# A change to a kernel

A Trainium2 kernel in raw Bass. Each change is traced through the code before it is run; then its result is given, and at the end why.

## The inputs

The reference program's inputs, by name, type and shape:

~~~text
x: float32 [8, 256, 256]
ctx_1024: float32 [8, 77, 256]
mask_Bx1xSxS2_ff1: float32 [8, 1, 256, 77]
g_xattn: float32 [1]
g_ffn: float32 [1]
L0_xattn_wq_w: float32 [256, 256]
L0_xattn_wq_b: float32 [256]
L0_xattn_wk_w: float32 [256, 256]
L0_xattn_wk_b: float32 [256]
L0_xattn_wv_w: float32 [256, 256]
L0_xattn_wv_b: float32 [256]
L0_xattn_wo_w: float32 [256, 256]
L0_xattn_wo_b: float32 [256]
L0_ffn_router_w: float32 [256, 4]
L0_ffn_router_b: float32 [4]
L0_ffn_w1: float32 [4, 256, 1024]
L0_ffn_w3: float32 [4, 256, 1024]
L0_ffn_w2: float32 [4, 1024, 256]
~~~

## The kernel

This version passes the check below. Parts that the changes do not touch are left out, as marked.

~~~python
from contextlib import ExitStack
import numpy as np
import concourse.bass as bass
from concourse import mybir
from concourse.alu_op_type import AluOpType as ALU
ACT = mybir.ActivationFunctionType
F32 = mybir.dt.float32
F32R = mybir.dt.float32r
AX = mybir.AxisListType
P = 128
B, SQ, D = 8, 256, 256
SK = 77
H, DH = 16, 16
E, F = 4, 1024
T = B * SQ
NT = T // P
QT = SQ // P
DC = D // P
HG = H // DC
GK = HG * SK
BK = 4 * SK
NC = -(-GK // P)
ROWS = [min(P, GK - c * P) for c in range(NC)]
HEAD0 = [c * P // SK for c in range(NC)]
VH = DH + 1
WIDTH = [((c * P + ROWS[c] - 1) // SK - HEAD0[c] + 1) * VH for c in range(NC)]
VC = max(WIDTH)
NS = 2 * QT
FC = F // P
TC = 512
NTC = T // TC
WN = (2 * DC * F + FC * D)
PW = 512
NPC = WN // PW
EARLY = NPC - B
MASKED = 1e9
EPS = 1e-5
def constants():
    row = np.arange(NC * P)
    ident = np.eye(P, dtype=np.float32)
    head_rows = (np.arange(P)[:, None] // DH == np.arange(HG)[None]).astype(np.float32)
    owner = np.zeros((P, NC, VC), np.float32)
    for c in range(NC):
        rows, cols = c * P + np.arange(ROWS[c])[:, None], HEAD0[c] * VH + np.arange(WIDTH[c])[None]
        owner[:ROWS[c], c, :WIDTH[c]] = rows // SK == cols // VH
    spread = (row[None] % SK == np.arange(SK)[:, None]).astype(np.float32)
    tie = (np.arange(E)[None, :] < np.arange(E)[:, None]).astype(np.float32).reshape(1, E * E)
    tie = np.repeat(tie, P, 0)
    return {"ident": ident, "head_rows": head_rows, "owner": owner.reshape(P, NC * VC), "spread": spread, "tie": tie}
def flamingo_block(nc, x, ctx_in, mask, g_xattn, g_ffn, wq, bq, wk, bk, wv, bv, wo, bo,
                   rw, rb, w1, w3, w2, ident_in, head_rows_in, owner_in, spread_in, tie_in, out):
    with ExitStack() as keep:
        def sb(name, shape, dt=F32, stack=keep):
            return stack.enter_context(nc.sbuf_tensor(name, shape, dt))
        def sem(name):
            return keep.enter_context(nc.semaphore(name))
# ... lines 57 to 68 left out
        att = ExitStack()
        maskt = sb("maskt", [P, NT, SK], stack=att)
        ctxs = stage[0:SK].rearrange("p i n -> p (i n)").rearrange("p (b d) -> p b d", b=B)
        ctxT = sb("ctxT", [P, DC, B * SK], stack=att)
        kT = sb("kT", [P, DC, B * SK], stack=att)
        vals = sb("vals", [SK, B, H * VH], stack=att)
        wqs = sb("wqs", [P, DC, D], stack=att)
        wks = sb("wks", [P, DC, D], stack=att)
# ... lines 77 to 83 left out
        ident = sb("ident", [P, P], stack=att)
        head_rows = sb("head_rows", [P, HG], stack=att)
        owner = sb("owner", [P, NC, VC], stack=att)
        spread = sb("spread", [SK, NC * P], stack=att)
        half = sb("half", [P, NT], stack=att)
        stats1 = sb("stats1", [P, NT, 6], stack=att)
# ... lines 90 to 94 left out
        mv = sb("mv", [P, QT, 2], stack=att)
        vareps = sb("vareps", [P, QT], stack=att)
        rstd = sb("rstd", [P, QT], stack=att)
        xn = sb("xn", [P, QT, D], stack=att)
        xn2 = sb("xn2", [P, QT, D], stack=att)
        xnT = sb("xnT", [P, DC, SQ], stack=att)
        xn2T = sb("xn2T", [P, DC, SQ], stack=att)
        qT = sb("qT", [P, DC, SQ], stack=att)
        kblock = sb("kblock", [P, DC, HG, SK], stack=att)
        vblock = sb("vblock", [P, NC, B, DC, VC], stack=att)
        score = sb("score", [P, NS, HG, SK], stack=att)
        zero_at = sb("zero_at", [P, HG, SK], stack=att)
        lowest = sb("lowest", [P, 2, HG], stack=att)
        prob = sb("prob", [P, 2, HG * SK], stack=att)
        probT = sb("probT", [P, 2, NC, P], stack=att)
        rden = sb("rden", [P, HG], stack=att)
        av = sb("av", [P, 2, HG, VH], stack=att)
        ctxn = sb("ctxn", [P, QT, H, DH], stack=att)
        ctxnT = sb("ctxnT", [P, DC, SQ], stack=att)
        ps_scores = [att.enter_context(nc.psum_tensor(f"ps_scores{i}", [P, 2, 512], F32)) for i in range(2)]
        ps_probT = att.enter_context(nc.psum_tensor("ps_probT", [P, 2, 512], F32))
        ps_av = att.enter_context(nc.psum_tensor("ps_av", [P, HG, VH], F32))
        ps_misc = att.enter_context(nc.psum_tensor("ps_misc", [P, 512], F32))
        ld_first = sem("ld_first")
        ld_ctx = sem("ld_ctx")
# ... lines 120 to 129 left out
        stat2_step, aggr2_step, stat2_done, rstd2_done, norm2_done = sem("stat2_step"), sem("aggr2_step"), sem("stat2_done"), sem("rstd2_done"), sem("norm2_done")
        xT_done, xT_copied = sem("xT_done"), sem("xT_copied")
        q_done, q_copied = sem("q_done"), sem("q_copied")
        kblock_done = sem("kblock_done")
        vspread_done, vblock_done = sem("vspread_done"), sem("vblock_done")
        ctxT_done, ctxT_copied = sem("ctxT_done"), sem("ctxT_copied")
        biased = sem("biased")
        scores_done, masked, soft_step, shifted, lowered = sem("scores_done"), sem("masked"), sem("soft_step"), sem("shifted"), sem("lowered")
        exp_done, turned, turned_copied = sem("exp_done"), sem("turned"), sem("turned_copied")
        av_done, rden_done, av_copied, ctx_done = sem("av_done"), sem("rden_done"), sem("av_copied"), sem("ctx_done")
# ... lines 140 to 147 left out
        def piece(e, k):
            m, q = divmod(k, 4)
            if m < 2:
                c, h = divmod(q, 2)
                return (w1, w3)[m][e:e + 1, c * P:(c + 1) * P, h * PW:(h + 1) * PW].rearrange("o p n -> p o n")
            return w2[e, 2 * q * P:2 * (q + 1) * P, :].rearrange("(c p) n -> p c n", p=P)
        def load_piece(eng, e, k, place):
            src = piece(e, k)
            eng.dma_start(stage[:, place].rearrange("p (c n) -> p c n", c=src.shape[1]), src).then_inc(staged[place], 16)
        def wide(ap, n):
            return ap.unsqueeze(1).to_broadcast([ap.shape[0], n, ap.shape[1]])
        with nc.Block() as block:
            @block.sync
            def _(sp):
# ... lines 162 to 174 left out
                sp.wait_ge(ctx_turned, DC)
                for k in range(EARLY):
                    load_piece(sp, 0, k, k)
                for b in range(B):
                    sp.wait_ge(w_lo_done[0], b + 1)
                    load_piece(sp, 0, EARLY + b, 0)
            @block.scalar
            def _(act):
# ... lines 183 to 188 left out
                for dst, src in ((bvs[:], bv), (bos[:], bo), (rbias[:], rb), (gate_in[:, 0:1], g_xattn), (gate_in[:, 1:2], g_ffn)):
                    act.dma_start(dst, src.unsqueeze(0).to_broadcast([P, src.shape[0]])).then_inc(ld_ctx, 16)
                act.dma_start(tie[:], tie_in.rearrange("p (i j) -> p i j", i=E)).then_inc(ld_ctx, 16)
                act.wait_ge(ld_ctx, LD_CTX)
                act.activation(tanh_g[:], gate_in[:], ACT.Tanh).then_inc(tanh_done, 1)
                def norm(b):
                    if isinstance(b, int) and b < 2:
                        act.wait_ge(mean_off_done, b + 1)
                    if not (isinstance(b, int) and b == 0):
                        act.wait_ge(xT_done, b)
                    for t in range(QT):
                        act.activation(xn[:, t], xall[:, bass.ds(b * QT + t, 1), :].rearrange("p o d -> p (o d)"), ACT.Identity,
                                       bias=mean_off[:, bass.ds(b * QT + t, 1)], scale=rstd1[:, bass.ds(b * QT + t, 1)]).then_inc(norm_done, 1)
                norm(0)
                for g in range(DC):
                    act.wait_ge(keys_done, g + 1)
                    act.activation(kT[:, g, :].rearrange("p (h n) -> p h n", h=2), ps_scores[g][:, :, 0:4 * SK],
                                   ACT.Identity, bias=bks[:, g:g + 1]).then_inc(keys_copied, 1)
                def xT_copy(b):
                    act.wait_ge(xT_done, b + 1)
                    act.copy(xnT[:].rearrange("p c n -> p (c n)"), ps_misc[:]).then_inc(xT_copied, 1)
                def q_copy(b):
                    act.wait_ge(q_done, b + 1)
                    act.activation(qT[:, 0, :], ps_misc[:, 0:SQ], ACT.Identity, bias=bqs[:, 0:1]).then_inc(q_copied, 1)
                    act.activation(qT[:, 1, :], ps_misc[:, SQ:], ACT.Identity, bias=bqs[:, 1:2]).then_inc(q_copied, 1)
                def exponent(b, s, first):
                    n = NS * b + s
                    act.wait_ge(lowered, n + 1)
                    if not (first and s < 2):
                        act.wait_ge(turned, n - 1)
                    act.activation(prob[:, s % 2], score[:, s].rearrange("p h k -> p (h k)"), ACT.Exp, scale=-1.0).then_inc(exp_done, 1)
                def probT_copy(b, s, first):
                    n = NS * b + s
                    act.wait_ge(turned, n + 1)
                    if not (first and s < 2):
                        act.wait_ge(av_done, n - 1)
                    act.copy(probT[:, s % 2, 0:4], ps_probT[:, 0, :].rearrange("p (c n) -> p c n", c=4)).then_inc(turned_copied, 1)
                    act.copy(probT[0:ROWS[4], s % 2, 4], ps_probT[0:ROWS[4], 1, 0:P]).then_inc(turned_copied, 1)
                def av_copy(b, s, first):
                    n = NS * b + s
                    act.wait_ge(av_done, n + 1)
                    if not (first and s < 2):
                        act.wait_ge(ctx_done, n - 1)
                    act.copy(av[:, s % 2], ps_av[:]).then_inc(av_copied, 1)
                def ctxT_copy(b):
                    act.wait_ge(ctxT_done, b + 1)
                    act.copy(ctxnT[:].rearrange("p c n -> p (c n)"), ps_misc[:]).then_inc(ctxT_copied, 1)
                def body(b, first=False, last=False):
                    if not last:
                        norm(b + 1)
                    if not first:
                        av_copy(b - 1, 2, False)
                        probT_copy(b - 1, 3, False)
                    if not last:
                        xT_copy(b + 1)
                    exponent(b, 0, first)
                    if not first:
                        av_copy(b - 1, 3, False)
                    probT_copy(b, 0, first)
                    if not first:
                        ctxT_copy(b - 1)
                    exponent(b, 1, first)
                    av_copy(b, 0, first)
                    probT_copy(b, 1, first)
                    exponent(b, 2, first)
                    if not last:
                        q_copy(b + 1)
                    av_copy(b, 1, first)
                    probT_copy(b, 2, first)
                    exponent(b, 3, first)
                    weights_hi(b + EARLY, 0, b + 2)
                def weights_hi(k, place, turn):
                    act.wait_ge(staged[place], 16 * turn)
                    act.copy(wa_hi[:, bass.ds(k * PW, PW)], stage[:, place]).then_inc(w_hi_done[place], 1)
                for k in range(EARLY):
                    weights_hi(k, k, 1)
                xT_copy(0)
                q_copy(0)
                body(0, first=True)
                with act.Fori(1, B - 1) as b:
                    body(b)
                body(B - 1, last=True)
                av_copy(B - 1, 2, False)
                probT_copy(B - 1, 3, False)
                av_copy(B - 1, 3, False)
                ctxT_copy(B - 1)
                for b in range(B):
                    act.wait_ge(x2T_done, b + 1)
                    if b:
                        act.wait_ge(xlo_done, b)
                        act.wait_ge(lg_done, b)
# ... lines 280 to 283 left out
            def _(pool):
                pool.memset(half[:], -0.5).then_inc(cleared, 1)
                pool.memset(vals[:], 1.0).then_inc(cleared, 1)
                def rsqrt(i, t0, t1):
                    pool.wait_ge(stat_done, i + 1)
                    pool.tensor_tensor(rstd1[:, t0:t1], vareps1[:, t0:t1], half[:, t0:t1], ALU.pow).then_inc(rstd_done, 1)
                def rsqrt2(b):
                    pool.wait_ge(stat2_done, b + 1)
                    if b:
                        pool.wait_ge(norm2_done, 2 * b)
                    pool.tensor_tensor(rstd[:], vareps[:], half[:, 0:QT], ALU.pow).then_inc(rstd2_done, 1)
                def keys(b, g):
                    if not (isinstance(b, int) and b == 0):
                        pool.wait_ge(scores_done, NS * (b - 1) + QT * (g + 1))
                    pool.tensor_tensor(kblock[:, g], wide(kT[:, g, bass.ds(b * SK, SK)], HG),
                                       head_rows[:].unsqueeze(2).to_broadcast([P, HG, SK]), ALU.mult).then_inc(kblock_done, 1)
                def bias_add(b):
                    pool.wait_ge(norm_done, 2 * b + 2)
                    pool.tensor_tensor(xall[:, bass.ds(b * QT, QT), :], xall[:, bass.ds(b * QT, QT), :], wide(bos[:], QT),
                                       ALU.add).then_inc(biased, 1)
                def lower(b, s):
                    pool.wait_ge(shifted, NS * b + s + 1)
                    pool.tensor_tensor(score[:, s], score[:, s], lowest[:, s % 2].unsqueeze(2).to_broadcast([P, HG, SK]),
                                       ALU.subtract).then_inc(lowered, 1)
                def body(b, first=False, last=False):
                    lower(b, 0)
                    if not last:
                        keys(b + 1, 0)
                    lower(b, 1)
                    if not last:
                        bias_add(b + 1)
                    lower(b, 2)
                    if not last:
                        keys(b + 1, 1)
                    lower(b, 3)
                    weights_lo(b + EARLY, 0, b + 2)
                def weights_lo(k, place, turn):
                    cols = bass.ds(k * PW, PW)
                    pool.wait_ge(w_hi_done[place], turn)
                    pool.tensor_tensor(wa_lo[:, cols], stage[:, place], wa_hi[:, cols].bitcast(F32), ALU.subtract).then_inc(w_lo_done[place], 1)
                pool.wait_ge(cleared, 1)
                rsqrt(0, 0, QT)
                pool.wait_ge(keys_copied, 2)
                keys(0, 0)
                keys(0, 1)
                pool.wait_ge(tanh_done, 1)
                pool.tensor_scalar(bos[:], bos[:], tanh_g[:, 0:1], 0.0, ALU.mult, ALU.add).then_inc(bo_ready, 1)
                pool.wait_ge(bo_ready, 1)
                bias_add(0)
                rsqrt(1, QT, NT)
                for k in range(EARLY):
                    weights_lo(k, k, 1)
                body(0, first=True)
                with pool.Fori(1, B - 1) as b:
                    body(b)
                body(B - 1, last=True)
                for b in range(B):
                    rsqrt2(b)
            @block.vector
            def _(dve):
                def wait_apart(signal, value):
                    dve.wait_ge(ld_first, 16 * 2)
                    dve.wait_ge(signal, value)
                def stats_of_x(t0, t1):
                    for t in range(t0, t1):
                        dve.bn_stats(stats1[:, t], xall[:, t]).then_inc(stat_step, 1)
                    dve.wait_ge(stat_step, t1)
                    for t in range(t0, t1):
                        dve.bn_aggr(mv1[:, t], stats1[:, t]).then_inc(aggr_step, 1)
                    dve.wait_ge(aggr_step, t1)
                    dve.tensor_scalar(vareps1[:, t0:t1], mv1[:, t0:t1, 1], EPS, None, ALU.add).then_inc(stat_done, 1)
                def off_mean(i, t0, t1):
                    dve.wait_ge(rstd_done, i + 1)
                    dve.scalar_tensor_tensor(out=mean_off[:, t0:t1], in0=mv1[:, t0:t1, 0], scalar=-1.0, in1=rstd1[:, t0:t1],
                                             op0=ALU.mult, op1=ALU.mult).then_inc(mean_off_done, 1)
                def residual(b):
                    dve.wait_ge(wo_done, b + 1)
                    dve.wait_ge(biased, b + 1)
                    dve.scalar_tensor_tensor(out=xall[:, bass.ds(b * QT, QT), :], in0=ps_misc[:].rearrange("p (t d) -> p t d", t=QT),
                                             scalar=tanh_g[:, 0:1], in1=xall[:, bass.ds(b * QT, QT), :],
                                             op0=ALU.mult, op1=ALU.add).then_inc(x2_done, 1)
                def stat2(b):
# ... lines 366 to 374 left out
                    if not (isinstance(b, int) and b == 0):
                        dve.wait_ge(rstd2_done, b)
                    dve.tensor_scalar(vareps[:], mv[:, :, 1], EPS, None, ALU.add).then_inc(stat2_done, 1)
                def norm2(b):
                    dve.wait_ge(rstd2_done, b + 1)
                    if not (isinstance(b, int) and b == 0):
                        dve.wait_ge(x2T_done, b)
                    for t in range(QT):
                        dve.tensor_scalar(xn2[:, t], xall[:, bass.ds(b * QT + t, 1), :].rearrange("p o d -> p (o d)"),
                                          mv[:, t, 0:1], rstd[:, t:t + 1], ALU.subtract, ALU.mult).then_inc(norm2_done, 1)
                def softmax(b, s, first, fill=()):
                    n = NS * b + s
                    t = s % QT
                    sc = score[:, s]
                    fill = list(fill)
                    def between():
                        if fill:
                            fill.pop(0)()
                    dve.wait_ge(scores_done, n + 1)
                    if not first:
                        dve.wait_ge(exp_done, n + 1 - NS)
                    mk = maskt[:, bass.ds(b * QT + t, 1), :].unsqueeze(2).to_broadcast([P, 2, 4, SK])
                    dve.tensor_tensor(sc.rearrange("p (a h) k -> p a h k", a=2), ps_scores[s % 2][:, :, 0:BK].rearrange("p a (h k) -> p a h k", h=4),
                                      mk, ALU.mult).then_inc(masked, 1)
                    between()
                    dve.wait_ge(masked, n + 1)
                    dve.tensor_scalar(zero_at[:], sc, 0.0, MASKED, ALU.is_equal, ALU.mult).then_inc(soft_step, 1)
                    between()
                    dve.wait_ge(soft_step, 2 * n + 1)
                    dve.tensor_tensor(sc, sc, zero_at[:], ALU.add).then_inc(soft_step, 1)
                    between()
                    dve.wait_ge(soft_step, 2 * n + 2)
                    dve.tensor_reduce(lowest[:, s % 2], sc, AX.X, ALU.min).then_inc(shifted, 1)
                    while fill:
                        between()
                def divide(b, s, first):
                    n = NS * b + s
                    dve.wait_ge(av_copied, n + 1)
                    if not (first and s == 0):
                        dve.wait_ge(ctx_done, n)
                    dve.reciprocal(rden[:], av[:, s % 2, :, DH]).then_inc(rden_done, 1)
                def context(b, s, first):
                    n = NS * b + s
                    g, t = s // QT, s % QT
                    dve.wait_ge(rden_done, n + 1)
                    if not first:
                        dve.wait_ge(ctxT_done, b)
                    dve.tensor_tensor(ctxn[:, t, g * HG:(g + 1) * HG, :], av[:, s % 2, :, 0:DH],
                                      rden[:].unsqueeze(2).to_broadcast([P, HG, DH]), ALU.mult).then_inc(ctx_done, 1)
                def finish(b, s, first):
                    return [lambda: divide(b, s, first), lambda: context(b, s, first)]
                def values(c, i):
                    dve.wait_ge(vspread_done, 2 * c + i + 1)
                    n = WIDTH[c]
                    half_b = slice(i * B // 2, (i + 1) * B // 2)
                    dve.tensor_tensor(vblock[0:ROWS[c], c, half_b, :, 0:n].rearrange("p b g n -> p (b g) n"),
                                      ps_scores[c % 2][0:ROWS[c], i, 0:B * n].rearrange("p (a n) -> p a n", n=n),
                                      wide(owner[0:ROWS[c], c, 0:n], B), ALU.mult).then_inc(vblock_done, 1)
                def split2(b):
                    dve.wait_ge(xhi_done, b + 1)
                    dve.tensor_tensor(xt_lo[:, :, b * SQ:(b + 1) * SQ], xn2T[:], xt_hi[:, :, b * SQ:(b + 1) * SQ].bitcast(F32),
                                      ALU.subtract).then_inc(xlo_done, 1)
                def logit(b):
                    dve.wait_ge(lg_done, b + 1)
                    dve.tensor_tensor(logits[:, bass.ds(b * QT, QT), :], ps_scores[b % 2][:, 1, 0:QT * E].rearrange("p (t e) -> p t e", t=QT),
                                      wide(rbias[:], QT), ALU.add).then_inc(lg_copied, 1)
                def body(b, first=False, last=False):
                    softmax(b, 0, first, [lambda: None, lambda: None] + ([] if first else finish(b - 1, 2, False)))
                    softmax(b, 1, first, [] if first else [lambda: None, lambda: None] + finish(b - 1, 3, False))
                    softmax(b, 2, first, [lambda: None, lambda: None] + finish(b, 0, first))
                    softmax(b, 3, first, [lambda: None, lambda: None] + finish(b, 1, first) + ([] if first else [lambda: residual(b - 1)]))
                dve.wait_ge(ld_first, 16 * 2)
                stats_of_x(0, QT)
                for c in range(DC):
                    dve.wait_ge(ctx_turned, c + 1)
                    dve.tensor_copy(ctxT[:, c, :].rearrange("p (h n) -> p h n", h=2), ps_scores[c][:, :, 0:4 * SK]).then_inc(ctx_copied, 1)
                off_mean(0, 0, QT)
                for i in range(2):
                    dve.wait_ge(vals_done, i + 1)
                    if i == 0:
                        dve.wait_ge(cleared, 2)
                    for j in range(4):
                        dve.tensor_tensor(vals[:, 4 * i + j, :].rearrange("p (h n) -> p h n", n=VH)[:, :, 0:DH],
                                          ps_scores[i][0:SK, j // 2, (j % 2) * D:(j % 2 + 1) * D].rearrange("p (h n) -> p h n", n=DH),
                                          bvs[0:SK, :].rearrange("p (h n) -> p h n", n=DH), ALU.add).then_inc(vals_copied, 1)
                for c in range(NC):
                    for i in range(2):
                        values(c, i)
                dve.wait_ge(tanh_done, 1)
                dve.wait_ge(ld_rest, 16 * 5)
                dve.tensor_scalar(maskt[:], maskt[:], -0.25, None, ALU.mult).then_inc(mask_ready, 1)
                stats_of_x(QT, NT)
                dve.wait_ge(mask_ready, 1)
                off_mean(1, QT, NT)
                body(0, first=True)
                with dve.Fori(1, B - 1) as b:
                    body(b)
                body(B - 1, last=True)
                for s in (2, 3):
                    divide(B - 1, s, False)
                    context(B - 1, s, False)
                residual(B - 1)
                for b in range(B):
                    stat2(b)
                    norm2(b)
                    if b:
                        split2(b - 1)
                        logit(b - 1)
                split2(B - 1)
                logit(B - 1)
            @block.tensor
            def _(pe):
                def turn_x(b, first):
                    pe.wait_ge(norm_done, 2 * b + 2)
                    if not (isinstance(b, int) and b == 0):
                        pe.wait_ge(q_copied, 2 * b)
                    if not first:
                        pe.wait_ge(x2_done, b - 2)
                    for c in range(DC):
                        for t in range(QT):
                            mm = pe.transpose(ps_misc[:, c * SQ + t * P:c * SQ + (t + 1) * P], xn[:, t, c * P:(c + 1) * P], ident[:])
                    mm.then_inc(xT_done, 1)
                def project_q(b, first):
                    pe.wait_ge(xT_copied, b + 1)
                    if not first:
                        pe.wait_ge(ctxT_copied, b - 1)
                    for g in range(DC):
                        for c in range(DC):
                            mm = pe.matmul(ps_misc[:, g * SQ:(g + 1) * SQ], wqs[:, c, g * P:(g + 1) * P], xnT[:, c, :],
                                           start=(c == 0), stop=(c == DC - 1))
                    mm.then_inc(q_done, 1)
                def spread_v(c, i):
                    if c >= 2:
                        pe.wait_ge(vblock_done, 2 * (c - 2) + i + 1)
                    for j in range(B // 2):
                        n = WIDTH[c]
                        mm = pe.matmul(ps_scores[c % 2][0:ROWS[c], i, j * 2 * n:(j + 1) * 2 * n].rearrange("p (g n) -> p g n", g=DC),
                                       spread[:, c * P:c * P + ROWS[c]],
                                       vals[:, i * B // 2 + j, :].rearrange("p (g n) -> p g n", g=DC)[:, :, HEAD0[c] * VH:HEAD0[c] * VH + n],
                                       start=True, stop=True)
                    mm.then_inc(vspread_done, 1)
                def scores(b, s, first):
                    g, t = s // QT, s % QT
                    if s == 0:
                        pe.wait_ge(q_copied, 2 * b + 2)
                    if t == 0:
                        pe.wait_ge(kblock_done, 2 * b + g + 1)
                    if not (first and s < 2):
                        pe.wait_ge(masked, NS * b + s - 1)
                    for h in range(2):
                        mm = pe.matmul(ps_scores[s % 2][:, h, 0:BK], qT[:, g, t * P:(t + 1) * P],
                                       kblock[:, g, 4 * h:4 * h + 4].rearrange("p h k -> p (h k)"), start=True, stop=True)
                    mm.then_inc(scores_done, 1)
                def turn_p(b, s, first):
                    pe.wait_ge(exp_done, NS * b + s + 1)
                    if not (first and s == 0):
                        pe.wait_ge(turned_copied, 2 * (NS * b + s))
                    for c in range(NC):
                        o = ps_probT[0:ROWS[c], c // 4, (c % 4) * P:(c % 4 + 1) * P]
                        mm = pe.transpose(o, prob[:, s % 2, c * P:c * P + ROWS[c]], ident[:])
                    mm.then_inc(turned, 1)
                def attend(b, s, first):
                    n, g = NS * b + s, s // QT
                    pe.wait_ge(turned_copied, 2 * (n + 1))
                    if not (first and s == 0):
                        pe.wait_ge(av_copied, n)
                    for c in range(NC):
                        w = WIDTH[c]
                        mm = pe.matmul(ps_av[:].rearrange("p h n -> p (h n)")[:, HEAD0[c] * VH:HEAD0[c] * VH + w], probT[0:ROWS[c], s % 2, c, :],
                                       vblock[0:ROWS[c], c, bass.ds(b, 1), g, 0:w].rearrange("p o n -> p (o n)"),
                                       start=(c == 0), stop=(c == NC - 1), skip_group_check=True)
                    mm.then_inc(av_done, 1)
                def turn_ctx(b, last):
                    pe.wait_ge(ctx_done, NS * (b + 1))
                    if last:
                        pe.wait_ge(x2_done, b)
                    else:
                        pe.wait_ge(xT_copied, b + 3)
                    for g in range(DC):
                        for t in range(QT):
                            mm = pe.transpose(ps_misc[:, g * SQ + t * P:g * SQ + (t + 1) * P],
                                              ctxn[:, t, g * HG:(g + 1) * HG, :].rearrange("p h n -> p (h n)"), ident[:])
                    mm.then_inc(ctxT_done, 1)
                def project_o(b, last):
                    pe.wait_ge(ctxT_copied, b + 1)
                    if not last:
                        pe.wait_ge(q_copied, 2 * (b + 3))
                    for t in range(QT):
                        for g in range(DC):
                            mm = pe.matmul(ps_misc[:, t * D:(t + 1) * D], ctxnT[:, g, t * P:(t + 1) * P], wos[:, g, :],
                                           start=(g == 0), stop=(g == DC - 1))
                    mm.then_inc(wo_done, 1)
                def body(b, first=False, last=False):
                    if not first:
                        turn_p(b - 1, 3, False)
                    scores(b, 1, first)
                    if not last:
                        turn_x(b + 1, first)
                    if not first:
                        attend(b - 1, 3, False)
                    turn_p(b, 0, first)
                    scores(b, 2, first)
                    if not first:
                        turn_ctx(b - 1, last)
                    attend(b, 0, first)
                    turn_p(b, 1, first)
                    scores(b, 3, first)
                    if not last:
                        project_q(b + 1, first)
                    attend(b, 1, first)
                    if not first:
                        project_o(b - 1, last)
                    turn_p(b, 2, first)
                    if not last:
                        scores(b + 1, 0, False)
                    attend(b, 2, first)
                pe.wait_ge(ld_first, 16 * 2)
                pe.wait_ge(ld_ctx, LD_CTX)
                for c in range(DC):
                    for b in range(B):
                        mm = pe.transpose(ps_scores[c][:, b // 4, (b % 4) * SK:(b % 4 + 1) * SK], ctxs[:, b, c * P:(c + 1) * P], ident[0:SK, 0:SK])
                    mm.then_inc(ctx_turned, 1)
                pe.wait_ge(ctx_copied, 2)
                for g in range(DC):
                    for h in range(2):
                        for c in range(DC):
                            mm = pe.matmul(ps_scores[g][:, h, 0:4 * SK], wks[:, c, g * P:(g + 1) * P], ctxT[:, c, h * 4 * SK:(h + 1) * 4 * SK],
                                           start=(c == 0), stop=(c == DC - 1))
                    mm.then_inc(keys_done, 1)
                turn_x(0, True)
                for i in range(2):
                    pe.wait_ge(keys_copied, i + 1)
                    for j in range(4):
                        for c in range(DC):
                            mm = pe.matmul(ps_scores[i][0:SK, j // 2, (j % 2) * D:(j % 2 + 1) * D], ctxT[:, c, (4 * i + j) * SK:(4 * i + j + 1) * SK],
                                           wvs[:, c, :], start=(c == 0), stop=(c == DC - 1))
                    mm.then_inc(vals_done, 1)
                pe.wait_ge(ld_rest, 16 * 5)
                project_q(0, True)
                pe.wait_ge(vals_copied, B)
                for c in range(NC):
                    for i in range(2):
                        spread_v(c, i)
                pe.wait_ge(vblock_done, 2 * NC)
                scores(0, 0, True)
                body(0, first=True)
                with pe.Fori(1, B - 1) as b:
                    body(b)
                body(B - 1, last=True)
                turn_p(B - 1, 3, False)
                attend(B - 1, 3, False)
                turn_ctx(B - 1, True)
                project_o(B - 1, True)
                for b in range(B):
                    if True:
                        pe.wait_ge(norm2_done, 2 * b + 2)
                        for c in range(DC):
                            for t in range(QT):
# ... lines 633 to 652 left out
        ps_g = ffn.enter_context(nc.psum_tensor("ps_g", [P, 2, TC], F32))
        ps_u = ffn.enter_context(nc.psum_tensor("ps_u", [P, 2, TC], F32))
        ps_y = ffn.enter_context(nc.psum_tensor("ps_y", [P, TC // P, D], F32))
# ... lines 656 to 658 left out
        TPC = TC // P
        wsets = ((wa_hi, wa_lo), (wb_hi, wb_lo))
        CF = NTC * FC
        LOADS = NTC - 1
        def w_in(e, m, part):
            return wsets[e % 2][part][:, m * DC * F:(m + 1) * DC * F].rearrange("p (c n) -> p c n", c=DC)
        def w_out(e, part):
            return wsets[e % 2][part][:, 2 * DC * F:].rearrange("p (c n) -> p c n", c=FC)
        def landed(e, j, i):
            return LOADS * e + j + (B + 1 if i == 0 else 1)
        with nc.Block() as block:
            @block.sync
            def _(sp):
                for e in range(E - 1):
                    for j in range(1, NTC):
                        for i in range(4):
                            if True:
                                sp.wait_ge(w_lo_done[i], landed(e, j, i) - 1)
                            load_piece(sp, e + 1, 4 * (j - 1) + i, i)
                for j in range(NTC):
                    sp.wait_ge(y_added, TPC * ((E - 1) * NTC + j + 1))
                    sp.dma_start(out[2 * j:2 * j + 2].rearrange("b (t p) d -> p (b t) d", p=P), xall[:, TPC * j:TPC * (j + 1), :]).then_inc(out_written, 16)
                sp.wait_ge(out_written, 16 * NTC)
            @block.scalar
            def _(act):
                act.wait_ge(rt_step, 2)
                act.activation(rt_p[:], rt_p[:], ACT.Exp).then_inc(rt_exp, 1)
                def step(e, j, f):
                    n = e * CF + j * FC + f
                    act.wait_ge(gate_done, n + 1)
                    if not (isinstance(n, int) and n < 2):
                        act.wait_ge(hid_done, n - 1)
                    act.activation(act_g[:, f % 2], ps_g[:, f % 2], ACT.Silu).then_inc(silu_done, 1)
                    act.wait_ge(hid_done, n + 1)
                    if not (isinstance(n, int) and n < 2):
                        act.wait_ge(y_step, n - 1)
                    act.copy(hid_hi[:, f % 2], hid[:]).then_inc(hid_hi_done, 1)
                def weights_hi(e, j, i):
                    act.wait_ge(staged[i], 16 * landed(e, j, i))
                    act.copy(wsets[(e + 1) % 2][0][:, bass.ds((4 * (j - 1) + i) * PW, PW)], stage[:, i]).then_inc(w_hi_done[i], 1)
                for e in range(E):
                    for f in range(FC):
                        step(e, 0, f)
                    with act.Fori(1, NTC) as j:
                        for f in range(FC):
                            step(e, j, f)
                            if e + 1 < E and f % 2:
                                weights_hi(e, j, f // 2)
            @block.vector
            def _(dve):
                steps = [0]
                def link(ins):
                    steps[0] += 1
                    ins.then_inc(rt_step, 1)
                    dve.wait_ge(rt_step, steps[0])
                def over(ap):
                    return ap.unsqueeze(2).to_broadcast([P, NT, E])
                link(dve.tensor_reduce(rt_s[:], logits[:], AX.X, ALU.max))
                link(dve.tensor_tensor(rt_p[:], logits[:], over(rt_s[:]), ALU.subtract))
                dve.wait_ge(rt_exp, 1)
                link(dve.tensor_reduce(rt_s[:], rt_p[:], AX.X, ALU.add))
                link(dve.reciprocal(rt_s[:], rt_s[:]))
                link(dve.tensor_tensor(rt_p[:], rt_p[:], over(rt_s[:]), ALU.mult))
                other = rt_p[:].unsqueeze(2).to_broadcast([P, NT, E, E])
                own = rt_p[:].unsqueeze(3).to_broadcast([P, NT, E, E])
                link(dve.tensor_tensor(rt_a[:], other, own, ALU.is_equal))
                link(dve.tensor_tensor(rt_a[:], rt_a[:], tie[:].unsqueeze(1).to_broadcast([P, NT, E, E]), ALU.mult))
                link(dve.tensor_tensor(rt_b[:], other, own, ALU.is_gt))
                link(dve.tensor_tensor(rt_a[:], rt_a[:], rt_b[:], ALU.add))
                link(dve.tensor_reduce(gates[:], rt_a[:], AX.X, ALU.add))
                link(dve.tensor_scalar(gates[:], gates[:], 2.0, None, ALU.is_lt))
                link(dve.tensor_tensor(gates[:], gates[:], rt_p[:], ALU.mult))
                link(dve.tensor_reduce(rt_s[:], gates[:], AX.X, ALU.add))
                link(dve.reciprocal(rt_s[:], rt_s[:]))
                link(dve.tensor_scalar(rt_s[:], rt_s[:], tanh_g[:, 1:2], None, ALU.mult))
                link(dve.tensor_tensor(gates[:], gates[:], over(rt_s[:]), ALU.mult))
                def step(e, j, f):
                    n = e * CF + j * FC + f
                    dve.wait_ge(silu_done, n + 1)
                    dve.wait_ge(up_done, n + 1)
                    if not (isinstance(n, int) and n < 1):
                        dve.wait_ge(hid_lo_done, n)
                    dve.tensor_tensor(hid[:], act_g[:, f % 2], ps_u[:, f % 2], ALU.mult).then_inc(hid_done, 1)
                    dve.wait_ge(hid_hi_done, n + 1)
                    dve.tensor_tensor(hid_lo[:, f % 2], hid[:], hid_hi[:, f % 2].bitcast(F32), ALU.subtract).then_inc(hid_lo_done, 1)
                def add(e, j):
                    dve.wait_ge(y_step, FC * (e * NTC + j + 1))
                    if not (e == 0 and isinstance(j, int) and j == 0):
                        dve.wait_ge(y_added, TPC * (e * NTC + j))
                    for t in range(TPC):
                        tok = xall[:, bass.ds(j * TPC + t, 1), :].rearrange("p o d -> p (o d)")
                        gate = gates[:, bass.ds(j * TPC + t, 1), e:e + 1].rearrange("p o d -> p (o d)")
                        dve.scalar_tensor_tensor(out=tok, in0=ps_y[:, t], scalar=gate, in1=tok, op0=ALU.mult, op1=ALU.add).then_inc(y_added, 1)
                def weights_lo(e, j, i):
                    hi, lo = (w[:, bass.ds((4 * (j - 1) + i) * PW, PW)] for w in wsets[(e + 1) % 2])
                    dve.wait_ge(w_hi_done[i], landed(e, j, i))
                    dve.tensor_tensor(lo, stage[:, i], hi.bitcast(F32), ALU.subtract).then_inc(w_lo_done[i], 1)
# ... lines 756 to 769 left out
            def _(pe):
# ... lines 771 to 783 left out
                def down(e, j, f):
                    n = e * CF + j * FC + f
                    pe.wait_ge(hid_lo_done, n + 1)
                    if f == 0 and not (e == 0 and isinstance(j, int) and j == 0):
                        pe.wait_ge(y_added, TPC * (e * NTC + j))
                    for t in range(TPC):
                        hh, hl = (h[:, f % 2, t * P:(t + 1) * P] for h in (hid_hi, hid_lo))
                        for i, (a, w) in enumerate(((hh, w_out(e, 0)), (hh, w_out(e, 1)), (hl, w_out(e, 0)))):
                            mm = pe.matmul(ps_y[:, t], a, w[:, f, :], start=(f == 0 and i == 0 and t % 2 == 0),
                                           stop=(f == FC - 1 and i == 2), skip_group_check=True)
                    mm.then_inc(y_step, 1)
                def wait_weights(e, k):
                    i = k % 4
                    if e:
                        pe.wait_ge(w_lo_done[i], landed(e - 1, k // 4 + 1, i))
                    else:
                        pe.wait_ge(w_lo_done[i], landed(0, 0, i))
                for e in range(E):
# ... lines 802 to 809 left out
                    with pe.Fori(1, NTC) as j:
                        for f in range(FC):
                            up(e, j, f)
                            if f:
                                down(e, j, f - 1)
                            else:
                                down(e, j - 1, FC - 1)
                down(E - 1, NTC - 1, FC - 1)
        ffn.close()
LD_CTX = 16 * 14
_CONST = ["ident", "head_rows", "owner", "spread", "tie"]
_INS = ["x", "ctx_1024", "mask_Bx1xSxS2_ff1", "g_xattn", "g_ffn", "L0_xattn_wq_w", "L0_xattn_wq_b", "L0_xattn_wk_w",
        "L0_xattn_wk_b", "L0_xattn_wv_w", "L0_xattn_wv_b", "L0_xattn_wo_w", "L0_xattn_wo_b", "L0_ffn_router_w",
        "L0_ffn_router_b", "L0_ffn_w1", "L0_ffn_w3", "L0_ffn_w2"]
def kernel(**inputs):
# ... lines 825 to 828 left out
    for name, a in [(n, inputs[n]) for n in _INS] + list(constants().items()):
        a = np.ascontiguousarray(a)
        arrays[f"in_{name}"] = a
        args.append(nc.dram_tensor(f"in_{name}", a.shape, mybir.dt.from_np(a.dtype), kind="ExternalInput").ap())
    result = nc.dram_tensor("out_x", (B, SQ, D), F32, kind="ExternalOutput").ap()
# ... lines 834 to 837 left out
~~~

## The check

Each version is built for the chip and then run in the instruction-level simulator with its race detector on. The run must end, and the outputs must be finite and agree with the reference within bounds. A version can fail by a data race, a semaphore race, a deadlock, NaN or inf, wrong values, a read of memory that it has not written, or a refusal by the build. The simulator fills memory that was never written with NaN and refuses most reads of bytes that still belong to an earlier tile.

## Change 1, to the kernel above

~~~diff
--- before.py
+++ after.py
@@ -104,7 +104,7 @@
         vblock = sb("vblock", [P, NC, B, DC, VC], stack=att)
         score = sb("score", [P, NS, HG, SK], stack=att)
         zero_at = sb("zero_at", [P, HG, SK], stack=att)
-        lowest = sb("lowest", [P, 2, HG], stack=att)
+        lowest = sb("lowest", [P, NS, HG], stack=att)
         prob = sb("prob", [P, 2, HG * SK], stack=att)
         probT = sb("probT", [P, 2, NC, P], stack=att)
         rden = sb("rden", [P, HG], stack=att)
@@ -241,22 +241,23 @@
                         probT_copy(b - 1, 3, False)
                     if not last:
                         xT_copy(b + 1)
-                    exponent(b, 0, first)
+                    exponent(b, 1, first)
                     if not first:
                         av_copy(b - 1, 3, False)
                     probT_copy(b, 0, first)
+                    if not last:
+                        q_copy(b + 1)
+                    exponent(b, 2, first)
                     if not first:
                         ctxT_copy(b - 1)
-                    exponent(b, 1, first)
                     av_copy(b, 0, first)
                     probT_copy(b, 1, first)
-                    exponent(b, 2, first)
-                    if not last:
-                        q_copy(b + 1)
+                    exponent(b, 3, first)
+                    weights_hi(b + EARLY, 0, b + 2)
                     av_copy(b, 1, first)
                     probT_copy(b, 2, first)
-                    exponent(b, 3, first)
-                    weights_hi(b + EARLY, 0, b + 2)
+                    if not last:
+                        exponent(b + 1, 0, False)
                 def weights_hi(k, place, turn):
                     act.wait_ge(staged[place], 16 * turn)
                     act.copy(wa_hi[:, bass.ds(k * PW, PW)], stage[:, place]).then_inc(w_hi_done[place], 1)
@@ -264,6 +265,7 @@
                     weights_hi(k, k, 1)
                 xT_copy(0)
                 q_copy(0)
+                exponent(0, 0, True)
                 body(0, first=True)
                 with act.Fori(1, B - 1) as b:
                     body(b)
@@ -303,19 +305,19 @@
                                        ALU.add).then_inc(biased, 1)
                 def lower(b, s):
                     pool.wait_ge(shifted, NS * b + s + 1)
-                    pool.tensor_tensor(score[:, s], score[:, s], lowest[:, s % 2].unsqueeze(2).to_broadcast([P, HG, SK]),
+                    pool.tensor_tensor(score[:, s], score[:, s], lowest[:, s].unsqueeze(2).to_broadcast([P, HG, SK]),
                                        ALU.subtract).then_inc(lowered, 1)
                 def body(b, first=False, last=False):
                     lower(b, 0)
                     if not last:
                         keys(b + 1, 0)
                     lower(b, 1)
+                    lower(b, 2)
                     if not last:
                         bias_add(b + 1)
-                    lower(b, 2)
+                    lower(b, 3)
                     if not last:
                         keys(b + 1, 1)
-                    lower(b, 3)
                     weights_lo(b + EARLY, 0, b + 2)
                 def weights_lo(k, place, turn):
                     cols = bass.ds(k * PW, PW)
@@ -404,7 +406,7 @@
                     dve.tensor_tensor(sc, sc, zero_at[:], ALU.add).then_inc(soft_step, 1)
                     between()
                     dve.wait_ge(soft_step, 2 * n + 2)
-                    dve.tensor_reduce(lowest[:, s % 2], sc, AX.X, ALU.min).then_inc(shifted, 1)
+                    dve.tensor_reduce(lowest[:, s], sc, AX.X, ALU.min).then_inc(shifted, 1)
                     while fill:
                         between()
                 def divide(b, s, first):
@@ -439,10 +441,9 @@
                     dve.tensor_tensor(logits[:, bass.ds(b * QT, QT), :], ps_scores[b % 2][:, 1, 0:QT * E].rearrange("p (t e) -> p t e", t=QT),
                                       wide(rbias[:], QT), ALU.add).then_inc(lg_copied, 1)
                 def body(b, first=False, last=False):
-                    softmax(b, 0, first, [lambda: None, lambda: None] + ([] if first else finish(b - 1, 2, False)))
-                    softmax(b, 1, first, [] if first else [lambda: None, lambda: None] + finish(b - 1, 3, False))
-                    softmax(b, 2, first, [lambda: None, lambda: None] + finish(b, 0, first))
-                    softmax(b, 3, first, [lambda: None, lambda: None] + finish(b, 1, first) + ([] if first else [lambda: residual(b - 1)]))
+                    for s in range(NS - 1):
+                        softmax(b, s, first, [] if first else [lambda: None, lambda: None] + finish(b - 1, s + 1, False))
+                    softmax(b, 3, first, [lambda: None, lambda: None] + finish(b, 0, first) + ([] if first else [lambda: residual(b - 1)]))
                 dve.wait_ge(ld_first, 16 * 2)
                 stats_of_x(0, QT)
                 for c in range(DC):
@@ -470,7 +471,7 @@
                 with dve.Fori(1, B - 1) as b:
                     body(b)
                 body(B - 1, last=True)
-                for s in (2, 3):
+                for s in (1, 2, 3):
                     divide(B - 1, s, False)
                     context(B - 1, s, False)
                 residual(B - 1)
@@ -496,8 +497,6 @@
                     mm.then_inc(xT_done, 1)
                 def project_q(b, first):
                     pe.wait_ge(xT_copied, b + 1)
-                    if not first:
-                        pe.wait_ge(ctxT_copied, b - 1)
                     for g in range(DC):
                         for c in range(DC):
                             mm = pe.matmul(ps_misc[:, g * SQ:(g + 1) * SQ], wqs[:, c, g * P:(g + 1) * P], xnT[:, c, :],
@@ -549,7 +548,7 @@
                     if last:
                         pe.wait_ge(x2_done, b)
                     else:
-                        pe.wait_ge(xT_copied, b + 3)
+                        pe.wait_ge(q_copied, 2 * (b + 3))
                     for g in range(DC):
                         for t in range(QT):
                             mm = pe.transpose(ps_misc[:, g * SQ + t * P:g * SQ + (t + 1) * P],
@@ -557,8 +556,6 @@
                     mm.then_inc(ctxT_done, 1)
                 def project_o(b, last):
                     pe.wait_ge(ctxT_copied, b + 1)
-                    if not last:
-                        pe.wait_ge(q_copied, 2 * (b + 3))
                     for t in range(QT):
                         for g in range(DC):
                             mm = pe.matmul(ps_misc[:, t * D:(t + 1) * D], ctxnT[:, g, t * P:(t + 1) * P], wos[:, g, :],
@@ -567,26 +564,27 @@
                 def body(b, first=False, last=False):
                     if not first:
                         turn_p(b - 1, 3, False)
-                    scores(b, 1, first)
+                    scores(b, 2, first)
                     if not last:
                         turn_x(b + 1, first)
                     if not first:
                         attend(b - 1, 3, False)
                     turn_p(b, 0, first)
-                    scores(b, 2, first)
+                    scores(b, 3, first)
+                    if not last:
+                        project_q(b + 1, first)
+                    attend(b, 0, first)
                     if not first:
                         turn_ctx(b - 1, last)
-                    attend(b, 0, first)
                     turn_p(b, 1, first)
-                    scores(b, 3, first)
-                    if not last:
-                        project_q(b + 1, first)
+                    if not last:
+                        scores(b + 1, 0, False)
                     attend(b, 1, first)
                     if not first:
                         project_o(b - 1, last)
                     turn_p(b, 2, first)
                     if not last:
-                        scores(b + 1, 0, False)
+                        scores(b + 1, 1, False)
                     attend(b, 2, first)
                 pe.wait_ge(ld_first, 16 * 2)
                 pe.wait_ge(ld_ctx, LD_CTX)
@@ -617,6 +615,7 @@
                         spread_v(c, i)
                 pe.wait_ge(vblock_done, 2 * NC)
                 scores(0, 0, True)
+                scores(0, 1, True)
                 body(0, first=True)
                 with pe.Fori(1, B - 1) as b:
                     body(b)
~~~

### Trace

1. Hunks in order.
- `lowest` grows from [P, 2, HG] to [P, NS, HG], 64 to 128 bytes per partition.
- Scalar `body`: `exponent` runs one step earlier, `exponent(b + 1, 0, False)` closes the body, and `q_copy`, `ctxT_copy` and `weights_hi` move. `exponent(0, 0, True)` enters the prologue.
- Pool: `lower` indexes `lowest[:, s]`; `bias_add` and `keys(b + 1, 1)` each move one place later.
- Vector: the reduce writes `lowest[:, s]`; `finish` is delayed, with (b-1, 1..3) in softmax 0..2 and (b, 0) in softmax 3. The tail covers s = 1, 2, 3.
- Tensor: `project_q` loses its `ctxT_copied` wait, `turn_ctx` waits on `q_copied`, and `project_o` loses its `q_copied` wait. `scores` runs two steps ahead, and `scores(0, 1, True)` enters the prologue.

2. `lowest` and `score`. Could the reduce at step n overwrite minima that Pool still reads? The slot's previous reader is `lower` n-4. Softmax n starts with `dve.wait_ge(exp_done, n + 1 - NS)`, so exponent n-4 is complete, and that one waited `lowered` ≥ n-3. Both slot reuses are covered by the chain. At b = 0 no earlier user exists. Growth is 64 bytes; both uses stay within four slots.

3. `ps_scores` and the earlier scores. `scores` n waits `masked` ≥ n-1, meaning the mask of n-2, the previous reader of that pair of banks, has finished.
- Prologue: `scores(0, 1, True)` skips this, but `pe.wait_ge(vblock_done, 2 * NC)` precedes it, so the last `values` read of both pairs is over.
- `scores(1, 0, False)`: n = 4, needs masked ≥ 3; `scores(1, 1, False)`: n = 5, needs 4. Body 0 makes four.
- Keys: `scores(0, 1)` has t = 1 and no kblock wait, but `scores(0, 0)` just before waited `kblock_done` ≥ 1, and g is 0 for both. `scores(b, 2)` waits 2b+2.

4. `kblock` and `qT` overwrites. `keys(b + 1, 0)` waits scores_done ≥ 4b+2 and `keys(b + 1, 1)` waits 4b+4, which are the last readers of each half. `q_copy(b + 1)` waits on `project_q(b + 1)`, which follows `scores(b, 3)` on the tensor queue; the Trainium skill's TensorE page states that matmuls complete in program order. So `qT` is free when rewritten.

5. `ps_misc`, with two waits removed. The new order per body is `turn_x(b + 1)`, `project_q(b + 1)`, `turn_ctx(b - 1)`, `project_o(b - 1)`.
- `turn_x(b + 1)` waits q_copied ≥ 2b+2 and x2_done ≥ b-1. At b = 3 that is residuals 0 and 1; residual(1) belongs to body 2, the preceding user. Good.
- `project_q(b + 1)` waits `xT_copied` ≥ b+2, the reader of `turn_x(b + 1)`. The dropped `ctxT_copied` wait guarded an interleaving that no longer occurs.
- `turn_ctx(b - 1)` waits q_copied ≥ 2(b+2), both copies of q(b+1). At b = 1 this is 6, supplied by `q_copy(2)`.
- `project_o(b - 1)` waits `ctxT_copied` ≥ b, the only reader since `turn_ctx`.
- Last: `turn_ctx(6, True)` waits x2_done ≥ 6, residuals 0 to 5; the tail's `turn_ctx(7, True)` waits 7, with residual(6) in vector body 7.
No reader of the bank is left unguarded.

6. `prob`, `probT`, `av`, `rden`, `ctxn`.
- `exponent` n waits turned ≥ n-1, so `turn_p` n-2 is over; `exponent(1, 0, False)` needs 3, given by `turn_p(0, 2)`.
- `probT_copy` waits av_done ≥ n-1 and `av_copy` waits ctx_done ≥ n-1: again the reader two steps back.
- `divide` waits ctx_done ≥ n, protecting the single `rden`.
- `context(b, 0)` now runs in softmax(b, 3) and overwrites `ctxn` of b-1. It waits ctxT_done ≥ b, hence `turn_ctx(b - 1)` complete. `context(0, 1, False)` in body 1 waits ctxT_done ≥ 0, harmless.
- Order on vector: (0,0) in body 0, (0,1) to (0,3) in body 1, (1,0) next; body 7 ends with (7,0) and the tail does 1, 2, 3. Each index is met once.

7. Does a cycle of waits arise in a middle body? Following b:
- `turn_p(b-1, 3)` needs exponent(b-1, 3) of the previous Scalar body. `scores(b, 2)` needs mask(b, 0), after softmax(b-1, 3), whose `residual(b - 2)` needs `project_o(b - 2)`, issued in the previous tensor body.
- Softmax(b, 0) calls `divide(b-1, 1)` before its reduce; `av_copy(b-1, 1)` stands before `exponent(b, 0)` in Scalar's previous body. Closed.
- Softmax(b, 1) needs `av_copy(b-1, 2)`, ahead of `exponent(b, 1)`; softmax(b, 2) needs `av_copy(b-1, 3)`, ahead of `exponent(b, 2)`. That copy waits ctx_done ≥ 4b-2, the context in softmax(b, 0).
- `q_copy(b + 1)` needs `scores(b, 3)`, so mask(b, 1), which needs no later Scalar work.
- `turn_ctx(b - 1)` waits ctx_done ≥ 4b from softmax(b, 2), whose scores were issued earlier; it does not need exponent(b, 3).
- `exponent(b, 3)` needs softmax(b, 3)'s reduce after `divide(b, 0)`, so `av_copy(b, 0)`, which precedes it on Scalar; `attend(b, 0)` is before `turn_ctx`. Turned ≥ 4b+2 comes from `turn_p(b, 1)`.
- `scores(b + 1, 0)` needs mask(b, 2) and `keys(b + 1, 0)`; `scores(b + 1, 1)` needs mask(b, 3). Neither waits on later tensor work.
- `exponent(b + 1, 0)` needs `divide(b, 1)`, hence `av_copy(b, 1)`, two calls earlier; it also needs residual(b-1), whose `project_o` needs only `ctxT_copy(b - 1)`, done earlier.
The chain always moves to earlier queue positions.

8. Edges and Pool. In the prologue, `exponent(0, 0, True)` now precedes `norm(1)`. Pool's `lower(0, 0)` needs `bias_add(0)` and `rsqrt(1)`, which need norm(0) and `stats_of_x(QT, NT)`, not norm(1). `turn_x(1)` follows later, and `scores(0, 0)`, `scores(0, 1)` are already queued, so it starts.
Moved `bias_add(b + 1)` waits norm_done 2b+4 and is consumed by `residual(b + 1)` much later. `weights_hi` waits staged[0] ≥ 16(b+2); the load needs w_lo_done ≥ b+1, from Pool's previous body. `weights_lo` follows it without needing later Scalar work.
In the tail, `av_copy(7, 3)` waits ctx_done ≥ 30, met by `context(7, 1)` in the vector tail, which needs only `av_copy(7, 1)`. No `exponent(8, 0)` is issued.

9. Semaphores and operands. Each altered wait counts increments of one engine in an unchanged order, so no count can be met by a different producer. No new operand kinds appear. Part of `stat2` and part of the kernel's start are left out; the handoffs of `stat2` still follow `residual(B - 1)`.

10. Weighing. No fault was found. The riskiest change is the removal of two `ps_misc` waits; `pe.wait_ge(q_copied, 2 * (b + 3))` in `turn_ctx`, along with `turn_x`'s `x2_done` wait, closes it. The delayed context over `ctxn` is closed by `dve.wait_ge(ctxT_done, b)`. The forecast is that the version passes.

Verdict before the run: it passes the check (chance of passing: 93 in 100).

### Result

The version passed the check.

## Why change 1 passed

A near version failed with a data race:

~~~text
RaceCondition: Single-core race (core 0)
WRITE(lowest) without proper synchronization with prior op READ(lowest) which is Pool instruction #18, but this WRITE is only synchronized with Pool instructions through #13.
Prior Instruction I-412 :  PL TensorTensor wait:S[shifted]>=1 out=[dt.float32@score_set:[[2464, 128], [1, 616]]] in=[dt.float32@score_set:[[2464, 128], [1, 616]], dt.float32@lowest_set:[[16, 128], [1, 8], [0, 77]]] op=AluOpType.subtract  update:S[lowered]++1
[cut]
~~~

From that version to this one:

~~~diff
--- before.py
+++ after.py
@@ -105,5 +105,5 @@
         score = sb("score", [P, NS, HG, SK], stack=att)
         zero_at = sb("zero_at", [P, HG, SK], stack=att)
-        lowest = sb("lowest", [P, 2, HG], stack=att)
+        lowest = sb("lowest", [P, NS, HG], stack=att)
         prob = sb("prob", [P, 2, HG * SK], stack=att)
         probT = sb("probT", [P, 2, NC, P], stack=att)
@@ -306,5 +306,5 @@
                 def lower(b, s):
                     pool.wait_ge(shifted, NS * b + s + 1)
-                    pool.tensor_tensor(score[:, s], score[:, s], lowest[:, s % 2].unsqueeze(2).to_broadcast([P, HG, SK]),
+                    pool.tensor_tensor(score[:, s], score[:, s], lowest[:, s].unsqueeze(2).to_broadcast([P, HG, SK]),
                                        ALU.subtract).then_inc(lowered, 1)
                 def body(b, first=False, last=False):
@@ -407,5 +407,5 @@
                     between()
                     dve.wait_ge(soft_step, 2 * n + 2)
-                    dve.tensor_reduce(lowest[:, s % 2], sc, AX.X, ALU.min).then_inc(shifted, 1)
+                    dve.tensor_reduce(lowest[:, s], sc, AX.X, ALU.min).then_inc(shifted, 1)
                     while fill:
                         between()
~~~

The easiest break was `lowest`. In the kernel before the change, `softmax(b, 2, ...)` carried `finish(b, 0, first)`. Its `divide` ran before the reduce and waited `av_copied`, a count reached only through `attend`, `turn_p`, `exponent` and so `lower(b, 0)`. With minima in two slots, that incidental chain made reuse safe.

The change delays `finish`: in later bodies softmax n divides step n-3, and the first body's first three softmaxes divide nothing. In `softmax(0, 2, ...)` nothing printed then orders the reader n-2 before the reduce. The near message fits: the READ waits `S[shifted]>=1`, which is `lower(0, 0)`, and `lowest` has a row of 16 elements, two slots of 8. The WRITE is likely the reduce of `softmax(0, 2, ...)`; the message cuts it off.

`lowest[:, s]` with NS slots moves reuse to n-4. There `dve.wait_ge(exp_done, n + 1 - NS)` already stands before the reduce, and exponent n-4 waited `lowered` ≥ n-3. The first body meets four fresh slots. The rule, from code and message, is that a slot's rewrite on another engine needs synchronization with its last reader, here a wait chain.

The trace in hindsight. The forecast was right. Step 2 decided it: four slots, reader n-4, closed by `exp_done`. It did not note that two slots had lost their guard, and step 10 ranked the removed `ps_misc` waits as riskiest instead, naming `ctxn` beside them.

Step 8 is false in "which needs only `av_copy(7, 1)`": `context(7, 1)` also waits `rden_done` ≥ 30 and `ctxT_done` ≥ 7, and its `divide` waits `ctx_done` ≥ 29. All are met by earlier work, so no deadlock follows.

The other counts hold on recount, among them `turn_ctx` at b = 1 needing 6 and `exponent(1, 0, False)` needing 3. The result settles the removed `ps_misc` waits in the simulator; a chip was not run. Step 9 left the unprinted part of `stat2` open.

To carry over. When a software-pipelined schedule delays a consumer, look for buffers whose reuse was ordered only through that consumer's waits. Recount which earlier step the remaining waits cover against the number of slots.
